# A change to a kernel

A Trainium2 kernel in raw Bass. Each change is traced through the code before it is run; then its result is given, and at the end why.

## The inputs

From the reference program:

~~~python
kernel_name = 'mk_seq_postln_d1_jaxref_r8_17b564'
~~~

The reference program's inputs, by name, type and shape:

~~~text
L0_attn_x: float32 [16, 512, 128]
L0_attn_Wz: float32 [128, 256]
L0_attn_Win: float32 [128, 648]
L0_attn_Wzg: float32 [256, 512]
L0_attn_Wout: float32 [512, 128]
L0_attn_dt_bias: float32 [8]
L0_attn_A_log: float32 [8]
L0_attn_D_param: float32 [8]
L0_ffn_P_w: float32 [64, 128]
L0_ffn_U1: float32 [12, 64]
L0_ffn_U2: float32 [12, 64]
L0_ffn_U3: float32 [12, 64]
L0_ffn_W1: float32 [12, 512, 128]
L0_ffn_W2: float32 [12, 128, 512]
L0_ffn_b2: float32 [12, 128]
~~~

## The kernel

This version passes the check below. Parts that the changes do not touch are left out, as marked.

~~~python
from contextlib import ExitStack
import numpy as np
import concourse.bass as bass
from concourse import mybir
F32 = mybir.dt.float32
F32R = mybir.dt.float32r
I32 = mybir.dt.int32
U32 = mybir.dt.uint32
ALU = mybir.AluOpType
ACT = mybir.ActivationFunctionType
AX = mybir.AxisListType
P = 128
D = 128
NB, T = 16, 512
NC = T // P
H, HD, NS = 8, 64, 64
NQ = H // 2
DI = H * HD
DZ = 2 * D
NK = DZ // P
E, TOPK = 12, 3
HID = 512
NH = HID // P
NG = E * D // T
EG = E // NG
NR = 3
WCOLS = 32
B2ROW = E * NC
LN_EPS = 1e-5
LOG_EXP = "natural_log_exp_and_others"
MIX_USES = (
    [("xT", "xT", 1), ("dwT", "dwT", 1), ("BC", "BC", 1), ("dtB", "dt_raw", 1)]
    + [(f"z{k}", "silu", k + 1) for k in range(NK)]
    + [(f"X{c}", "Xd", c + 1) for c in range(2)] + [("G", "Gm", 1), ("rates", "ends", 1), ("X2", "Xd", 3)]
    + [(f"zg{q}", "zg", q + 1) for q in range(NQ)]
    + [("X3", "Xd", 4), ("st01", "state", 2), ("st2", "state", 3)]
    + [(f"y{q}", "gated", q + 1) for q in range(NQ)]
    + [("out", "v", 1), ("lg", "lg", 1)]
)
MIX_USE = {u[0]: n for n, u in enumerate(MIX_USES)}
MIX_FIRST = (
    MIX_USES[:MIX_USE["X2"] + 1] + [("X3", "Xd", 4), ("st01", "state", 2), ("st2", "state", 3)]
# ... lines 43 to 52 stand in the diff
        self.reg, self.off = reg, off
    def prev(self):
        return Batch(self.reg, self.off - 1)
    def index(self):
        if self.reg is None:
            return self.off
        return self.reg + self.off if self.off else self.reg
# ... lines 60 to 63 left out
def layer_program(nc, x, Wz, Win, Wzg, Wout, dt_bias, A_log, D_param, P_w, U1T, U2T, U3T, W1T, W2T, b2, out):
    ctx = ExitStack()
    with ctx:
        def sb(name, shape, dt=F32):
            return ctx.enter_context(nc.sbuf_tensor(name, shape, dt))
# ... lines 69 to 73 left out
        wzg_hi, wzg_lo = sb("wzg_hi", [P, NK, DI], F32R), sb("wzg_lo", [P, NK, DI], F32R)
        wbdt = sb("wbdt", [P, NS + H])
        wout = sb("wout", [P, NQ, D])
        router = sb("router", [P, NR * E])
        b2_sb = sb("b2_sb", [P, NC, D])
# ... lines 79 to 84 left out
        xT = sb("xT", [P, T])
# ... lines 86 to 88 left out
        Xd = sb("Xd", [P, NC, DI])
# ... lines 90 to 92 left out
        S, St = sb("S", [P, NC - 1, NQ * HD]), sb("St", [P, NQ * HD])
        pw, ut = S[0:P_w.shape[0], 0, 0:D], S[0:P_w.shape[0], 0, D:2 * D]
        ctd = sb("ctd", [P, 2, T - P])
        dA_t, cum_t = sb("dA_t", [P, P]), sb("cum_t", [P, P])
        seg_b = [sb(f"seg_b{n}", [P, T]) for n in range(2)]
        zg = sb("zg", [P, NQ, T])
        dt_s = sb("dt_s", [P, 6, NC * H])
        delta, a_rows = sb("delta", [P, NC, H]), sb("a_rows", [P, H, NC])
# ... lines 101 to 104 left out
        silu = Wt[:, 0, :].rearrange("p (k t) -> p k t", k=NK)
# ... lines 106 to 110 left out
        dA_dram = nc.dram_tensor("dA_rows", (H, T), F32, kind="Internal").ap()
# ... lines 112 to 115 left out
        acc = sb("acc", [P, NC, D])
# ... lines 117 to 119 left out
        lg = fbuf[:, 3, 0:NC * NR * E].rearrange("p (g e) -> p g e", e=E)
# ... lines 121 to 127 left out
        xb = [ctx.enter_context(nc.psum_tensor(f"mix_bank{n}", [P, T], F32)) for n in range(NX)]
        hb = [ctx.enter_context(nc.psum_tensor(f"exp_bank{n}", [P, T], F32)) for n in range(NH)]
        rb = ctx.enter_context(nc.psum_tensor("turn_bank", [P, T], F32))
        unit = ctx.enter_context(nc.psum_tensor("unit_bank", [P, T], F32))
        prods = {}
        def product(name, n, step=1, start=0):
            prods[name] = Product(ctx.enter_context(nc.semaphore(name)), name, n, step, start)
        for name, n in dict(
            ps_xT=1, xT=1, xT_lo=1, ps_dtB=1, dt_raw=1, dt_v=15, dt_s=2, dt_q=1, a_split=1, ps_BC=1, BC=1,
            ps_z=NK, tanh=NK, silu=NK, silu_hi=NK, silu_lo=NK, ps_X=NC, Xd=NC, ps_zg=NQ, zg=NQ,
            ps_dA=1, dA=1, ecum=1, ps_G=1, Gm=1, ps_ends=1, ends=1, end_dt=1, Xde=NC - 1,
            ps_st=2, state=NC - 1, st_tmp=NC - 2, ctd=NQ, scan=H, G_dt=H, W=H,
            ps_yq=NQ, gated=NQ, ps_out=1, v=1,
            ln1_v=7, ln1_s=2, x1=1, ps_x1T=1, x1T=1, ps_lg=1, lg=1, rt_v=8, rt_s=1, dw=1, ps_dwT=1, dwT=1,
            xw=E, xw_hi=E + 1, xw_lo=E + 1, ps_h=E - 1, ps_h_full=NH, gelu=NH,
            gelu_hi=NH, gelu_lo=NH // 2, gelu_lo_v=NH // 2, ps_b2=1, acc=1,
            ps_y=NC * NG, comb=NC * (E + 1), ln2_v=7, ln2_s=2, o=1,
        ).items():
            product(name, n)
        product("G_skip", H, 1, 1)
        product("x_in", 1, 16)
        product("stored", 1, 16)
        product("dw_out", 1, 16)
# ... lines 151 to 161 stand in the diff
            p = prods[name]
            v = (b.off - p.start) * p.n * p.step + (p.n if k is None else k) * p.step
            seen = waited.setdefault(id(eng), {})
            if (b.reg is None and v <= 0) or seen.get(name, -10**9) >= v:
                return
            seen[name] = v
            eng.wait_ge(p.sem, v if b.reg is None else b.reg * (p.n * p.step) + v)
            if eng is SP:
                alone(SP)
        def alone(eng):
            eng.nop(nofuse=True)
        def sig(name, ins):
            p = prods[name]
            p.done += 1
            ins.then_inc(p.sem, p.step)
# ... lines 177 to 180 left out
        def mm3(ps, pairs, start=True, stop=True, before=lambda j: None):
            last = None
            n = len(pairs)
            for j, (s_hi, s_lo, m_hi, m_lo) in enumerate(pairs):
                before(j)
                nc.tensor.matmul(ps, s_hi, m_hi, start=start and j == 0, stop=False)
                nc.tensor.matmul(ps, s_hi, m_lo, start=False, stop=False)
# ... lines 188 to 221 stand in the diff
        NCAST = 7
        mix_stage = Xd[:, :, :].rearrange("p c n -> p (c n)")
        st_win, st_wz = mix_stage[:, 0:648], mix_stage[:, 648:904]
        st_wzg = Wt[:, 1, :].rearrange("p (k n) -> p k n", k=NK)
# ... lines 226 to 229 left out
        def setup(eng):
            if eng is SP:
                SP.dma_start(x_in[:, :, :], x[0].rearrange("(c p) d -> p c d", p=P)).then_inc(prods["x_in"].sem, 16)
                SP.dma_start(st_win, Win[:, :]).then_inc(sems["win"], 16)
                SP.dma_start(st_wz, Wz[:, :]).then_inc(sems["wz"], 16)
                SP.dma_start(bias_b[:, :], dt_bias.partition_broadcast(P)).then_inc(sems["decay_par"], 16)
# ... lines 236 to 242 stand in the diff
                    SP.dma_start(ut[:, r * E:(r + 1) * E], u[:, :]).then_inc(sems["small"], 16)
                load_w(SP, range(RING))
                SP.dma_start(acc[:, :, :], x_rows(Batch(None, 1))).then_inc(sems["x_first"], 16)
                SP.dma_start(wout[:, :, :], Wout.rearrange("(q p) n -> p q n", p=P)).then_inc(sems["small"], 16)
            if eng is PO:
                PO.memset(ident4[:, :], 0.0).then_inc(sems["ident"], 1)
                PO.wait_ge(sems["ident"], 1)
                PO.affine_select(out=ident4[:, :], in_=ident4[:, :], compare_op=ALU.not_equal, fill=1.0, base=0,
# ... lines 251 to 257 stand in the diff
                for m in (upper[:, :], strict):
                    PO.memset(m, 1.0).then_inc(sems["masks"], 1)
                PO.memset(dwpad[:, :, :], 0.0).then_inc(sems["masks"], 1)
                PO.iota(iota_i[:, :], pattern=[[1, E]], base=0, channel_multiplier=0).then_inc(sems["masks"], 1)
# ... lines 262 to 266 left out
            if eng is DVE:
                DVE.wait_ge(sems["win"], 16)
                DVE.wait_ge(sems["pad"], 1)
                round_rest(1, st_win[:, 0:2 * NS], wbc_hi[:, :], wbc_lo[:, :])
                DVE.tensor_copy(wbdt[:, 0:NS], st_win[:, 0:NS]).then_inc(sems["wbdt"], 1)
                DVE.tensor_copy(wbdt[:, NS:NS + H], st_win[:, 2 * NS:2 * NS + H]).then_inc(sems["wbdt"], 1)
            if eng is PE:
# ... lines 274 to 280 stand in the diff
                round_rest(2, st_wz, wz_hi[:, :], wz_lo[:, :])
                round_rest(3, st_win[:, 2 * NS + H:], wx_hi[:, :], wx_lo[:, :])
            if eng is PE:
                PE.wait_ge(sems["cast"], 1)
                PE.wait_ge(sems["wbdt"], 2)
        def setup_masks(eng):
            if eng is DVE:
# ... lines 288 to 291 left out
                DVE.tensor_copy(unit[:, :], ident4[:, :]).then_inc(sems["cast"], 1)
                DVE.wait_ge(sems["decay_par"], 48)
        def setup_zg(eng):
            if eng is AC:
                AC.wait_ge(sems["wzg"], 16)
                AC.activation(wzg_hi[:, :, :], st_wzg, ACT.Copy, scale=0.5).then_inc(sems["wzg_hi"], 1)
            if eng is DVE:
                DVE.wait_ge(sems["wzg_hi"], 1)
                DVE.scalar_tensor_tensor(wzg_lo[:, :, :], st_wzg, 0.5, wzg_hi[:, :, :].bitcast(F32),
                                         ALU.mult, ALU.subtract).then_inc(sems["cast"], 1)
                DVE.wait_ge(sems["cast"], NCAST)
        NW, RING, LATE = 2 * E, 4, 6
        N1, NHP, LO_V = 12, 2, (0, 1, 2, 3)
# ... lines 305 to 314 left out
        def w_stage(k):
            if k < N1:
                return fbuf[:, k % RING, :], sems[f"ring{k % RING}"], 16 * (k // RING + 1)
            slot = late_slot[k - N1]
            return late_stage[slot], sems[f"late{slot}"], 16 * late_slot[:k - N1 + 1].count(slot)
# ... lines 320 to 326 left out
        def rests(k):
            return sum(on_dve(j) == on_dve(k) for j in range(k + 1))
        def load_w(eng, ks):
            for k in ks:
                at, landed, n = w_stage(k)
                if eng is SP:
                    old = w_before(k)
                    if old >= 0:
                        if old >= NHP:
                            SP.wait_ge(sems["w_hi"], old - NHP + 1)
                        SP.wait_ge(sems["w_lo1" if on_dve(old) else "w_lo0"], rests(old))
                        SP.wait_ge(landed, n - 16)
                    SP.dma_start(at, w_tile(k)[0]).then_inc(landed, 16)
        def split_w(eng, ks):
            for k in ks:
                _, hi, lo = w_tile(k)
                at, landed, n = w_stage(k)
                if k < NHP:
                    if eng is DVE:
                        DVE.wait_ge(landed, n)
                        DVE.tensor_copy(hi, at).then_inc(sems["w_hi_v"], 1)
                        DVE.wait_ge(sems["w_hi_v"], k + 1)
                elif eng is AC:
                    AC.wait_ge(landed, n)
                    AC.copy(hi, at).then_inc(sems["w_hi"], 1)
                if eng is (DVE if on_dve(k) else PO):
                    if k >= NHP:
# ... lines 354 to 360 stand in the diff
            if eng in (PE, DVE, AC):
                eng.wait_ge(sems["w_lo0"], rests(N1 - 1))
                eng.wait_ge(sems["w_lo1"], len(LO_V))
                eng.wait_ge(sems["w_hi"], N1 - NHP)
        def second_weights_ready(eng):
            if eng is PE:
                PE.wait_ge(sems["b2_in"], 16 * NC)
            if eng in (PE, AC, DVE):
                eng.wait_ge(sems["w_lo0"], rests(NW - 1))
        def neg_a_ready(eng):
# ... lines 371 to 373 left out
            if eng is DVE:
                DVE.wait_ge(sems["alog"], 1)
                DVE.tensor_scalar(neg_a[:, :], neg_a[:, :], -1.0, None, ALU.mult).then_inc(sems["neg_a"], 1)
            if eng in (PO, DVE):
                eng.wait_ge(sems["neg_a"], 1)
# ... lines 379 to 394 stand in the diff
                ps = mix_bank(b, "xT")
                for c in range(NC):
                    last = PE.transpose(ps[:, tok(c)], xs[:, c, :], ident[:, :])
                sig("ps_xT", last)
            if eng is AC:
                wait(AC, "ps_xT", b)
                wait(AC, "ps_X" if early else "ps_yq", b.prev())
                if 0 in parts:
                    AC.copy(xT_hi[:, :], bank_of("xT", b)[:, :])
                if 1 in parts:
                    sig("xT", AC.copy(xT[:, :], bank_of("xT", b)[:, :]))
            if eng is DVE:
                wait(DVE, "xT", b)
                wait(DVE, "ps_X" if early else "ps_yq", b.prev())
                sig("xT_lo", DVE.tensor_tensor(xT_lo[:, :], xT[:, :], xT_hi[:, :].bitcast(F32), ALU.subtract))
        def mix_dt(eng, b):
            if eng is PE:
                wait(PE, "xT", b)
                ps = mix_bank(b, "dtB")
                for c in range(NC):
                    last = PE.matmul(ps[:, c * P:c * P + NS + H], xT[:, tok(c)], wbdt[:, :], start=True, stop=True)
                sig("ps_dtB", last)
            ps = bank_of("dtB", b)[:, :].rearrange("p (c n) -> p c n", c=NC)
            e, u, den, one, m, q = (dt_s[:, n, :] for n in range(6))
            flat = delta[:, :, :].rearrange("p c h -> p (c h)")
# ... lines 420 to 428 stand in the diff
            if eng is AC:
                if table:
                    AC.preload_act_table_set(LOG_EXP)
# ... lines 432 to 438 left out
            if eng is on:
                n = [0 if 0 in parts else 4]
# ... lines 441 to 443 left out
            if eng is on and 0 in parts:
                wait(on, "dt_raw", b)
# ... lines 446 to 470 left out
                sig("a_split", on.tensor_tensor(a_lo[:, :, :], a, a_hi[:, :, :].bitcast(F32), ALU.subtract))
        def mix_bc(eng, b):
            if eng is PE:
                wait(PE, "xT_lo", b)
                ps = mix_bank(b, "BC")
                sig("ps_BC", mm3(ps[:, :], [(wbc_hi[:, :], wbc_lo[:, :], xT_hi[:, :], xT_lo[:, :])]))
            if eng is AC:
                wait(AC, "ps_BC", b)
                wait(AC, "ps_G", b.prev())
                wait(AC, "ctd", b.prev())
                AC.copy(BT[0:NS, :], bank_of("BC", b)[0:NS, :])
                AC.copy(CT[0:NS, :], bank_of("BC", b)[NS:2 * NS, :])
                sig("BC", AC.copy(CT[NS:2 * NS, :], bank_of("BC", b)[NS:2 * NS, :]))
        def mix_load_next(eng, b):
            if eng is SP:
                wait(SP, "ps_xT", b)
                wait(SP, "x1", b)
                sig("x_in", SP.dma_start(x_in[:, :, :], x_rows(Batch(b.reg, b.off + 1))))
# ... lines 489 to 494 left out
        def mix_z(eng, b):
            for k in range(NK):
                if eng is PE:
                    wait(PE, "xT_lo", b)
                    ps = mix_bank(b, f"z{k}")
                    w = slice(k * P, (k + 1) * P)
                    sig("ps_z", mm3(ps[:, :], [(wz_hi[:, w], wz_lo[:, w], xT_hi[:, :], xT_lo[:, :])]))
                if eng is AC:
                    wait(AC, "ps_z", b, k + 1)
                    wait(AC, "ps_yq", b.prev())
                    sig("tanh", AC.activation(silu[:, k, :], bank_of(f"z{k}", b)[:, :], ACT.Tanh, scale=0.5))
                if eng is DVE:
                    wait(DVE, "tanh", b, k + 1)
                    sig("silu", DVE.scalar_tensor_tensor(silu[:, k, :], silu[:, k, :], 1.0, bank_of(f"z{k}", b)[:, :],
                                                         ALU.add, ALU.mult))
        def mix_silu_split(eng, b, on=PO):
            for k in range(NK):
                if eng is AC:
                    wait(AC, "silu", b, k + 1)
                    wait(AC, "ps_y", b.prev().prev())
                    sig("silu_hi", AC.copy(sp_hi[:, k, :], silu[:, k, :]))
                if eng is on:
                    wait(on, "silu_hi", b, k + 1)
                    sig("silu_lo", on.tensor_tensor(sp_lo[:, k, :], silu[:, k, :], sp_hi[:, k, :].bitcast(F32),
                                                    ALU.subtract))
        def mix_X(eng, b, cs, on=DVE):
            for c in cs:
                if eng is PE:
                    ps = mix_bank(b, f"X{c}")
                    sig("ps_X", mm3(ps[:, :], [(xT_hi[:, tok(c)], xT_lo[:, tok(c)], wx_hi[:, :], wx_lo[:, :])]))
                if eng is on:
                    wait(on, "ps_X", b, c + 1)
                    wait(on, "ps_yq", b.prev())
                    sig("Xd", (AC.copy if on is AC else DVE.tensor_copy)(Xd[:, c, :], bank_of(f"X{c}", b)[:, :]))
        def mix_zg(eng, b, ns=range(NQ)):
            for q in ns:
                if eng is PE:
                    wait(PE, "silu_lo", b)
                    ps = mix_bank(b, f"zg{q}")
                    w = slice(q * P, (q + 1) * P)
                    sig("ps_zg", mm3(ps[:, :], [(wzg_hi[:, k, w], wzg_lo[:, k, w], sp_hi[:, k, :], sp_lo[:, k, :])
                                                for k in range(NK)]))
                if eng is AC:
                    wait(AC, "ps_zg", b, q + 1)
                    wait(AC, "ps_out", b.prev())
                    sig("zg", AC.copy(zg[:, q, :], bank_of(f"zg{q}", b)[:, :]))
        R1 = slice(0, H * NC)
        def mix_rates(eng, b, start=True):
            if eng is PE:
                wait(PE, "a_split", b)
                ps = mix_bank(b, "rates")
                sig("ps_dA", PE.transpose(ps[R1, 0:P], a_rows[:, :, :].rearrange("p h c -> p (h c)"), ident[:, :]))
            if eng is AC:
                wait(AC, "ps_ends", b)
                wait(AC, "ecum", b.prev())
                wait(AC, "rates_out", b.prev())
                sig("dA", AC.activation(dA_t[R1, :], bank_of("rates", b)[R1, 0:P], ACT.Exp))
            if eng is DVE:
                wait(DVE, "dA", b)
                wait(DVE, "rates_out", b.prev())
                sig("ecum", DVE.tensor_tensor_scan(cum_t[R1, :], dA_t[R1, :], upper[R1, P - 1:P].to_broadcast([H * NC, P]),
                                                   1.0, ALU.mult, ALU.mult))
            if eng is SP:
                wait(SP, "dA", b)
                wait(SP, "scan", b.prev())
                sig("rates_out", SP.dma_start(dA_dram.rearrange("h (c t) -> (h c) t", t=P)[:, 1:P], dA_t[R1, 1:P]))
                wait(SP, "ecum", b)
# ... lines 562 to 569 stand in the diff
            if eng is SP:
# ... lines 571 to 577 stand in the diff
                sig(f"ctd_in{q % 2}", SP.dma_start(ctd[j * NS:(j + 1) * NS, q % 2, :],
                                                   cum_dram[2 * q + j, P:T].partition_broadcast(NS)))
        def mix_scores(eng, b):
            if eng is PE:
                wait(PE, "BC", b)
                ps = mix_bank(b, "G")
                for c in range(NC):
                    last = PE.matmul(ps[:, tok(c)], BT[:, tok(c)], CT[:, tok(c)], start=True, stop=True)
                sig("ps_G", last)
            if eng is AC:
                wait(AC, "ps_G", b)
                wait(AC, "G_dt", b.prev())
                sig("Gm", AC.copy(Gm[:, :, :].rearrange("p c t -> p (c t)"), bank_of("G", b)[:, :]))
        def mix_ends(eng, b):
            if eng is PE:
                wait(PE, "a_split", b)
# ... lines 594 to 609 left out
            if eng is PO:
# ... lines 611 to 615 left out
                for c in range(NC - 1):
                    wait(PO, "Xd", b, c + 1)
# ... lines 618 to 621 left out
        def mix_states(eng, b):
# ... lines 623 to 635 left out
            if eng is DVE:
                for c, (use, at, k) in enumerate(place):
# ... lines 638 to 642 left out
                    else:
# ... lines 644 to 648 left out
                        sig("state", DVE.tensor_tensor(S[:, c, :], St[:, :], ps, ALU.add))
        def mix_score_step(eng, b, h):
            G = Gh[h % 2]
            if eng is AC:
                wait(AC, "Gm", b)
                if h >= 2:
                    wait(AC, "W", b, h - 1)
                else:
                    wait(AC, "W", b.prev())
                for c in range(NC):
                    last = AC.activation(G[:, c, :], Gm[:, c, :], ACT.Copy, scale=delta[:, c, h:h + 1])
                sig("G_dt", last)
        def mix_score_skip(eng, b, h):
            G = Gh[h % 2]
            if eng is DVE:
# ... lines 664 to 681 stand in the diff
                sig("W", PO.tensor_tensor(W, W, Gh[h % 2][:, :, :].rearrange("p c t -> p (c t)"), ALU.mult))
        def mix_from_start(eng, b, q):
            if eng is DVE:
                wait(DVE, f"ctd_in{q % 2}", b, 2 * (q // 2 + 1))
                wait(DVE, "BC", b)
                sig("ctd", DVE.tensor_tensor(ctd[:, q % 2, :], ctd[:, q % 2, :], CT[:, P:T], ALU.mult))
        def skip_tables(eng):
            if eng is PO:
                PO.wait_ge(sems["decay_par"], 48)
                for n in range(2):
                    PO.tensor_tensor(row_b[n][:, :].rearrange("p (h t) -> p h t", h=NC),
                                     ident4[:, :].rearrange("p (h t) -> p h t", h=NC),
                                     d_b[:, n * NC:(n + 1) * NC].unsqueeze(2).to_broadcast([P, NC, P]),
                                     ALU.mult).then_inc(sems["diag"], 1)
        def mix_y_skip(eng, b, q):
            if eng is PE:
                ps = mix_bank(b, f"y{q}")
                PE.wait_ge(sems["diag"], 2)
                wait(PE, "Xd", b)
# ... lines 701 to 705 left out
        def mix_y(eng, b, q):
            if eng is PE:
                ps = mix_bank(b, f"y{q}")
                wait(PE, "W", b, 2 * q + 2)
# ... lines 710 to 727 left out
            if eng is DVE:
                wait(DVE, "ps_yq", b, q + 1)
                wait(DVE, "zg", b, q + 1)
                sig("gated", DVE.tensor_tensor(zg[:, q, :], bank_of(f"y{q}", b)[:, :], zg[:, q, :], ALU.mult))
        def mix_out(eng, b):
            if eng is PE:
                wait(PE, "gated", b)
# ... lines 735 to 781 left out
        def route_stats(eng, b, table=True):
# ... lines 783 to 788 left out
        def route_scale(eng, b):
            norm_apply(eng, b, "ln1", x_in, x1, "x1", lambda: wait(DVE, "acc", b.prev()))
        def route_transpose(eng, b):
            if eng is PE:
                wait(PE, "x1", b)
                wait(PE, "acc", b.prev())
# ... lines 795 to 801 left out
        def route_logits(eng, b, on=AC):
# ... lines 803 to 813 left out
                sig("lg", (AC.copy if on is AC else DVE.tensor_copy)(lg[:, :, :].rearrange("p (c r) e -> p c (r e)", c=NC),
                                  bank_of("lg", b)[:, :].rearrange("p (c n) -> p c n", c=NC)[:, :, 0:NR * E]))
        def route_weights(eng, b):
            NGR = NC * NR
            wide3 = [P, NGR, E]
            if eng is DVE:
                n = [0]
                wait(DVE, "lg", b)
# ... lines 822 to 853 left out
        def route_rows(eng, b):
            if eng is PE:
                wait(PE, "lg", b)
# ... lines 857 to 866 left out
            if eng is SP:
                wait(SP, "dwT", b)
# ... lines 869 to 889 left out
        def expert_split(eng, b, e, parts=(0, 1)):
# ... lines 891 to 893 left out
            for k, (n, cols) in enumerate(pieces):
                if k not in parts:
                    continue
                if eng is AC:
# ... lines 898 to 901 left out
                    elif e >= 2 and (b.reg is not None or b.off < NB - 1):
                        wait(AC, "ps_zg", Batch(b.reg, b.off + 1))
# ... lines 904 to 908 left out
        def expert_in(eng, b, e):
            if eng is PE:
                at = (e + 2) % NH
                wait(PE, "xw_lo", b, e + 2)
                for hc in range(NH):
                    if e == 0:
                        m = NC * NG - NH + hc
                        wait(PE, "comb", b.prev(), m // NG * (E + 1) + (m % NG + 1) * EG)
# ... lines 917 to 946 left out
        def expert_b2(eng, b):
            if eng is PE:
                wait(PE, "dwT", b)
                wait(PE, "xw", b)
                sig("ps_b2", PE.matmul(rb[:, :], rows[:, :], b2_sb[:, :, :].rearrange("p c d -> p (c d)"), start=True, stop=True))
            if eng is DVE:
# ... lines 953 to 955 left out
                sig("acc", DVE.tensor_tensor(acc[:, :, :], rb[:, :].rearrange("p (c d) -> p c d", c=NC), x1, ALU.add))
                wait(DVE, "acc", b)
        def expert_out(eng, b, c, gs=range(NG)):
            per = E + 1
            for g in gs:
                m = c * NG + g
                if eng is PE:
                    if m < NH:
                        wait(PE, "gelu", b, m + 1)
                    else:
                        before = m - NH
                        wait(PE, "comb", b, before // NG * per + (before % NG + 1) * EG)
# ... lines 968 to 982 left out
                            sig("comb", DVE.tensor_scalar(dst, ps, w, None, ALU.mult))
                        else:
                            sig("comb", DVE.scalar_tensor_tensor(dst, ps, w, dst, ALU.mult, ALU.add))
            if eng is DVE and NG - 1 in gs:
                wait(DVE, "comb", b, (c + 1) * per - 1)
                sig("comb", DVE.tensor_tensor(acc[:, c, :], acc[:, c, :], acc_odd[:, :], ALU.add))
# ... lines 989 to 1006 left out
        def body(eng, b, front_next, norm_before=True):
            p, nxt = b.prev(), Batch(b.reg, b.off + 1)
            ahead = [4]
# ... lines 1010 to 1015 left out
            elif eng is PE:
                wait(PE, "dwT", p)
                wait(PE, "Xd", b, 2)
            if norm_before:
                expert_prep(eng, p, 1)
            expert_in(eng, p, 0)
            if norm_before:
                mix_X(eng, b, [2])
                expert_norm_stats(eng, p.prev())
                mix_zg(eng, b)
                mix_X(eng, b, [3])
                norm_root(eng, p.prev(), "ln2")
            expert_prep(eng, p, 2)
            expert_in(eng, p, 1)
# ... lines 1030 to 1036 stand in the diff
            mix_score_step(eng, b, 1)
            e = 3
            k = N1 + LATE
            for q in range(NQ):
                mix_from_start(eng, b, q)
                if not norm_before:
                    split_w(eng, [k])
                    k += 1
                experts(eng, p, [e], ahead)
                if not norm_before and k < NW:
                    load_w(eng, [k])
                mix_score_skip(eng, b, 2 * q + 1)
                mix_decay(eng, b, 2 * q + 1)
                if q < NQ - 1:
# ... lines 1051 to 1086 left out
            if front_next:
                mix_bc(eng, nxt)
                mix_dt(eng, nxt)
            expert_out(eng, p, 3, range(0, 1))
            if front_next:
                mix_step(eng, nxt, table=False)
                mix_z(eng, nxt)
# ... lines 1094 to 1098 left out
            if front_next:
                mix_X(eng, nxt, [0, 1])
            expert_out(eng, p, 3, range(NG - 1, NG))
        def keep_busy(bank, n):
# ... lines 1103 to 1159 stand in the diff
        def start_dve(b, nxt):
            mix_x(DVE, b)
            setup_z(DVE)
            neg_a_ready(DVE)
# ... lines 1164 to 1180 stand in the diff
            mix_from_start(DVE, b, 0)
            for q in range(1, NQ):
                mix_decay(DVE, b, 2 * q)
# ... lines 1184 to 1196 stand in the diff
            route_weights(DVE, b)
            mix_rates(DVE, nxt)
            expert_row(DVE, b, 0)
            expert_row(DVE, b, 1)
            mix_states(DVE, nxt)
# ... lines 1202 to 1310 stand in the diff
            expert_prep(eng, b, 1)
            expert_in(eng, b, 0)
            expert_prep(eng, b, 2)
            expert_in(eng, b, 1)
            expert_prep(eng, b, 3)
            experts(eng, b, [2, 3], ahead)
# ... lines 1317 to 1320 left out
            experts(eng, b, [4, 5], ahead)
            expert_norm(eng, b.prev())
            experts(eng, b, range(6, E), ahead)
# ... lines 1324 to 1332 left out
        def program(eng):
# ... lines 1334 to 1351 left out
            if eng is SP:
                wait(SP, "stored", Batch(None, NB - 1))
# ... lines 1354 to 1393 left out
~~~

## The check

Each version is built for the chip and then run in the instruction-level simulator with its race detector on. The run must end, and the outputs must be finite and agree with the reference within bounds. A version can fail by a data race, a semaphore race, a deadlock, NaN or inf, wrong values, a read of memory that it has not written, or a refusal by the build. The simulator fills memory that was never written with NaN and refuses most reads of bytes that still belong to an earlier tile.

## Change 1, to the kernel above

~~~diff
--- before.py
+++ after.py
@@ -43,10 +43,13 @@
     + MIX_USES[MIX_USE["st2"] + 1:]
 )
 START_BANK = {(0, f"zg{q}"): q for q in range(4)}
+START_BANK.update({(0, f"X{c}"): c for c in range(4)})
 START_BANK.update({(0, "lg"): 2, (0, "dwT"): 3, (1, "BC"): 0, (1, "dtB"): 1, (1, "z0"): 2, (1, "z1"): 3,
-                   (1, "X0"): 0, (1, "X1"): 1})
-START_FREE = {(0, "lg"): ("silu", 1, 1), (0, "dwT"): ("silu", 1, 2), (1, "BC"): ("zg", 0, 1), (1, "dtB"): ("zg", 0, 2),
-              (1, "z0"): ("zg", 0, 3), (1, "z1"): ("zg", 0, 4), (1, "X0"): ("BC", 1, 1), (1, "X1"): ("dt_raw", 1, 1)}
+                   (1, "X0"): 0, (1, "X1"): 1, (1, "xT"): 4})
+START_FREE = {(0, f"zg{q}"): ("Xd", 0, q + 1) for q in range(4)}
+START_FREE.update({(0, "lg"): ("silu", 1, 1), (0, "dwT"): ("silu", 1, 2), (1, "BC"): ("zg", 0, 1),
+                   (1, "dtB"): ("zg", 0, 2), (1, "z0"): ("zg", 0, 3), (1, "z1"): ("zg", 0, 4),
+                   (1, "X0"): ("BC", 1, 1), (1, "X1"): ("dt_raw", 1, 1)})
 NX = 2
 class Batch:
     def __init__(self, reg, off):
@@ -151,11 +154,11 @@
         product("rates_out", 2, 16)
         for n in range(2):
             product(f"row_in{n}", E // 2, 16)
-            product(f"seg_in{n}", H // 2, 16)
+            product(f"seg_in{n}", H // 2, 16, 1)
             product(f"ctd_in{n}", NQ, 16)
         sems = {n: ctx.enter_context(nc.semaphore("set_" + n)) for n in
                 ("win", "wz", "wzg", "wbdt", "small", "decay_par", "ring0", "ring1", "ring2", "ring3",
-                 "late0", "late1", "late2", "late3", "late4", "late5", "diag", "b2_in", "x_first", "wzg_hi", "w_hi", "w_hi_v", "w_lo0", "w_lo1",
+                 "late0", "late1", "late2", "late3", "late4", "late5", "diag", "seg0", "seg1", "seg2", "seg3", "b2_zero", "b2_in", "x_first", "wzg_hi", "w_hi", "w_hi_v", "w_lo0", "w_lo1",
                  "ident", "masks", "cast", "chain", "alog", "neg_a", "ps_r", "router", "pad", "zero")}
         waited = {}
         def wait(eng, name, b, k=None):
@@ -188,34 +191,27 @@
                 last = nc.tensor.matmul(ps, s_lo, m_hi, start=False, stop=stop and j == n - 1)
             return last
         def mix_bank(b, use):
-            if b.off < 2 and b.reg is None and ((b.off, use) in START_BANK or (b.off, use) == (1, "xT")):
+            if (b.off, use) in START_BANK:
                 if (b.off, use) in START_FREE:
                     name, off, k = START_FREE[b.off, use]
                     wait(nc.tensor, name, Batch(None, off), k)
                 return bank_of(use, b)
-            uses = MIX_FIRST if first(b) else MIX_USES
-            n = [u[0] for u in uses].index(use)
-            assert n % NX == MIX_USE[use] % NX
-            if n >= NX:
-                before, owner = n - NX, b
-            else:
-                before, owner = max(m for m in range(len(MIX_USES)) if m % NX == n), b.prev()
-                uses = MIX_USES
-            name, reader, k = uses[before]
-            if b.off == 1 and owner.off == 1 and name in ("X0", "X1"):
-                owner = b.prev()
-                name, reader, k = ("out", "v", 1) if name == "X0" else (f"y{NQ - 1}", "gated", NQ)
-            if name == "dwT":
-                owner = owner.prev()
-            wait(nc.tensor, reader, owner, k)
-            return xb[n % NX]
+            n, before = MIX_USE[use] % NX, None
+            for i in range(max(b.off - 1, 0), b.off + 1):
+                for u in MIX_USES if i else MIX_FIRST:
+                    if (i, u[0]) == (b.off, use):
+                        break
+                    if MIX_USE[u[0]] % NX == n and (i, u[0]) not in START_BANK and not (i < 2 and u[0] == "dwT"):
+                        before = u, Batch(None, i)
+            if before:
+                (name, reader, k), owner = before
+                wait(nc.tensor, reader, owner.prev() if name == "dwT" else owner, k)
+            return xb[n]
         def first(b):
             return b.reg is None and b.off == 0
         def bank_of(use, b):
-            if b.reg is None and (b.off, use) in START_BANK:
-                return hb[START_BANK[b.off, use]]
-            if b.reg is None and (b.off, use) == (1, "xT"):
-                return rb
+            if (b.off, use) in START_BANK:
+                return (hb + [rb])[START_BANK[b.off, use]]
             return xb[MIX_USE[use] % NX]
         tok = lambda c: slice(c * P, (c + 1) * P)
         PE, DVE, AC, PO, SP = nc.tensor, nc.vector, nc.scalar, nc.gpsimd, nc.sync
@@ -236,7 +232,7 @@
                 SP.dma_start(neg_a[:, :], A_log.partition_broadcast(P)).then_inc(sems["decay_par"], 16)
                 SP.dma_start(d_b[:, :], D_param.partition_broadcast(P)).then_inc(sems["decay_par"], 16)
                 SP.dma_start(st_wzg, Wzg.rearrange("(k p) n -> p k n", p=P)).then_inc(sems["wzg"], 16)
-                SP.wait_ge(sems["pad"], 6)
+                SP.wait_ge(sems["pad"], 5)
                 SP.dma_start(dA_dram.rearrange("h (c t) -> (h c) t", t=P), cum_t[0:H * NC, :]).then_inc(sems["zero"], 16)
                 SP.dma_start(pw, P_w[:, :]).then_inc(sems["small"], 16)
                 for r, u in enumerate((U1T, U2T, U3T)):
@@ -251,7 +247,6 @@
                                  pattern=[[0, NC], [-1, P]], channel_multiplier=1).then_inc(sems["ident"], 1)
                 PO.memset(wbdt[:, :], 0.0).then_inc(sems["pad"], 1)
                 PO.memset(ut, 0.0).then_inc(sems["pad"], 1)
-                PO.memset(b2_sb[:, :], 0.0).then_inc(sems["pad"], 1)
                 PO.memset(rows[:, :], 0.0).then_inc(sems["pad"], 1)
                 PO.memset(BT[:, :], 0.0).then_inc(sems["pad"], 1)
                 PO.memset(cum_t[:, :], 0.0).then_inc(sems["pad"], 1)
@@ -274,7 +269,7 @@
                 PE.wait_ge(sems["ident"], 2)
             if eng is AC:
                 AC.preload_act_table_set(LOG_EXP)
-                AC.wait_ge(sems["pad"], 6)
+                AC.wait_ge(sems["pad"], 5)
         def setup_z(eng):
             if eng is DVE:
                 DVE.wait_ge(sems["wz"], 16)
@@ -354,7 +349,11 @@
                         eng.wait_ge(sems["w_hi"], k - NHP + 1)
                     eng.tensor_tensor(lo, at, hi.bitcast(F32), ALU.subtract).then_inc(sems["w_lo1" if on_dve(k) else "w_lo0"], 1)
         def load_b2(eng):
+            if eng is PO:
+                wait(PO, "scan", Batch(None, 0))
+                PO.memset(b2_sb[:, :, :], 0.0).then_inc(sems["b2_zero"], 1)
             if eng is SP:
+                SP.wait_ge(sems["b2_zero"], 1)
                 for c in range(NC):
                     SP.dma_start(b2_sb[B2ROW + c:B2ROW + E * NC:NC, c, :], b2[:, :]).then_inc(sems["b2_in"], 16)
         def first_weights_ready(eng):
@@ -379,16 +378,16 @@
         def router_product(eng):
             if eng is PE:
                 PE.wait_ge(sems["small"], 16 * 5)
-                PE.wait_ge(sems["pad"], 6)
-                PE.matmul(rb[:, 0:NR * E], pw, ut[:, 0:NR * E], start=True, stop=True).then_inc(sems["ps_r"], 1)
+                PE.wait_ge(sems["pad"], 5)
+                wait(PE, "Xd", Batch(None, 0), 1)
+                PE.matmul(hb[0][:, 0:NR * E], pw, ut[:, 0:NR * E], start=True, stop=True).then_inc(sems["ps_r"], 1)
             if eng is DVE:
                 DVE.wait_ge(sems["ps_r"], 1)
-                DVE.tensor_copy(router[:, :], rb[:, 0:NR * E]).then_inc(sems["router"], 1)
+                DVE.tensor_copy(router[:, :], hb[0][:, 0:NR * E]).then_inc(sems["router"], 1)
         def mix_x(eng, b, early=False, parts=(0, 1)):
             if eng is PE:
                 if early:
                     PE.wait_ge(sems["x_first"], 16)
-                    PE.wait_ge(sems["router"], 1)
                 else:
                     wait(PE, "x_in", b)
                 xs = acc if early else x_in
@@ -420,9 +419,12 @@
             if eng is AC:
                 wait(AC, "ps_dtB", b)
                 wait(AC, "ps_st", b.prev())
+                wait(AC, "G_dt", b.prev())
+                if first(b):
+                    sig("dt_raw", AC.copy(delta[:, :, :], ps[:, :, NS:NS + H]))
                 AC.copy(B_tok[:, :, :], ps[:, :, 0:NS])
-                wait(AC, "G_dt", b.prev())
-                sig("dt_raw", AC.copy(delta[:, :, :], ps[:, :, NS:NS + H]))
+                if not first(b):
+                    sig("dt_raw", AC.copy(delta[:, :, :], ps[:, :, NS:NS + H]))
         def mix_step(eng, b, on=PO, table=True, parts=(0, 1)):
             e, u, den, one, m, q = (dt_s[:, n, :] for n in range(6))
             flat = delta[:, :, :].rearrange("p c h -> p (c h)")
@@ -562,8 +564,8 @@
                 wait(SP, "ctd", b.prev())
                 sig("rates_out", SP.dma_start(cum_dram.rearrange("h (c t) -> (h c) t", t=P), cum_t[R1, :]))
                 wait(SP, "rates_out", b)
-                seg_row(b, 0)
-                seg_row(b, 1)
+                for h in range(2):
+                    seg_row(b, h)
                 if start:
                     start_rows(eng, b)
         def start_rows(eng, b):
@@ -571,7 +573,10 @@
                 start_row(b, 0)
                 start_row(b, 1)
         def seg_row(b, h):
-            sig(f"seg_in{h % 2}", SP.dma_start(seg_b[h % 2][:, :], dA_dram[h].partition_broadcast(P)))
+            if first(b):
+                SP.dma_start(first_seg[h % 4], dA_dram[h].partition_broadcast(P)).then_inc(sems[f"seg{h % 4}"], 16)
+            else:
+                sig(f"seg_in{h % 2}", SP.dma_start(seg_b[h % 2][:, :], dA_dram[h].partition_broadcast(P)))
         def start_row(b, q):
             wait(SP, "ps_yq", b if q >= 2 else b.prev(), q - 1 if q >= 2 else None)
             for j in range(2):
@@ -664,18 +669,24 @@
                 wait(DVE, "G_dt", b, h + 1)
                 flat = G[:, :, :].rearrange("p c t -> p (c t)")
                 sig("G_skip", DVE.scalar_tensor_tensor(flat, unit[:, :], d_b[:, h:h + 1], flat, ALU.mult, ALU.add))
+        first_seg = [seg_b[0][:, :], seg_b[1][:, :], acc[:, :, :].rearrange("p c d -> p (c d)"),
+                     b2_sb[:, :, :].rearrange("p c d -> p (c d)")]
         def mix_decay(eng, b, h):
             q, j = divmod(h, 2)
             W = Wt[:, q % 2, j * T:(j + 1) * T]
             if eng is DVE:
-                wait(DVE, f"seg_in{h % 2}", b, h // 2 + 1)
+                if first(b):
+                    DVE.wait_ge(sems[f"seg{h % 4}"], 16 * (h // 4 + 1))
+                else:
+                    wait(DVE, f"seg_in{h % 2}", b, h // 2 + 1)
                 wait(DVE, "ps_st", b)
                 if q >= 2:
                     wait(DVE, "ps_yq", b, q - 1)
-                sig("scan", DVE.tensor_tensor_scan(W, seg_b[h % 2][:, :], unit[:, :], 0.0, ALU.mult, ALU.add))
-            if eng is SP and h + 2 < H:
+                sig("scan", DVE.tensor_tensor_scan(W, first_seg[h % 4] if first(b) else seg_b[h % 2][:, :], unit[:, :], 0.0, ALU.mult, ALU.add))
+            ahead = 4 if first(b) else 2
+            if eng is SP and h + ahead < H:
                 wait(SP, "scan", b, h + 1)
-                seg_row(b, h + 2)
+                seg_row(b, h + ahead)
             if eng is PO:
                 wait(PO, "scan", b, h + 1)
                 wait(PO, "G_dt" if first(b) else "G_skip", b, h + 1)
@@ -1030,7 +1041,14 @@
             expert_prep(eng, p, 3)
             if norm_before:
                 mix_states(eng, b)
+            else:
+                split_w(eng, range(N1 + 4, N1 + 6))
+                if eng is AC:
+                    AC.wait_ge(sems["w_lo0"], rests(N1 + 4))
             mix_score_step(eng, b, 0)
+            if eng is SP and not norm_before:
+                SP.wait_ge(sems["w_lo0"], rests(N1 + 5))
+                mix_load_next(eng, p)
             experts(eng, p, [2], ahead)
             mix_score_skip(eng, b, 0)
             mix_decay(eng, b, 0)
@@ -1103,57 +1121,60 @@
             for _ in range(n):
                 PE.matmul(bank[:, 0:P], ident[:, :], ident[:, :], start=True, stop=True)
         def start_pe(b, nxt):
-            keep_busy(hb[3], 4)
+            keep_busy(rb, 4)
             mix_x(PE, b)
-            keep_busy(hb[3], 4)
+            keep_busy(rb, 6)
+            PE.wait_ge(sems["wbdt"], 2)
+            mix_dt(PE, b)
             setup_z(PE)
             mix_bc(PE, b)
-            mix_dt(PE, b)
             PE.wait_ge(sems["cast"], 3)
             mix_z(PE, b)
-            keep_busy(hb[3], 9)
             mix_X(PE, b, range(2))
             mix_scores(PE, b)
-            keep_busy(hb[3], 5)
+            mix_X(PE, b, [2])
             PE.wait_ge(sems["masks"], 6)
             PE.wait_ge(sems["cast"], 4)
             mix_rates(PE, b)
             mix_ends(PE, b)
-            mix_X(PE, b, range(2, 4))
+            mix_X(PE, b, [3])
+            mix_x(PE, nxt, True)
             router_product(PE)
-            keep_busy(hb[3], 4)
+            wait(PE, "xT", nxt)
+            keep_busy(rb, 8)
             mix_states(PE, b)
+            PE.wait_ge(sems["router"], 1)
             PE.wait_ge(sems["cast"], NCAST)
-            mix_zg(PE, b, range(3))
+            mix_zg(PE, b, range(2))
             mix_y_skip(PE, b, 0)
             mix_y(PE, b, 0)
-            mix_zg(PE, b, [3])
-            mix_x(PE, nxt, True)
+            mix_zg(PE, b, range(2, 4))
             mix_y_skip(PE, b, 1)
             mix_y(PE, b, 1)
+            mix_dt(PE, nxt)
             mix_bc(PE, nxt)
             mix_y_skip(PE, b, 2)
             mix_y(PE, b, 2)
-            mix_dt(PE, nxt)
+            mix_z(PE, nxt)
             mix_y_skip(PE, b, 3)
-            mix_z(PE, nxt)
             mix_y(PE, b, 3)
+            keep_busy(rb, 6)
             mix_out(PE, b)
             mix_X(PE, nxt, range(2))
             mix_scores(PE, nxt)
-            wait(PE, "Xd", nxt, 2)
-            keep_busy(hb[1], 10)
+            wait(PE, "silu", nxt)
+            keep_busy(hb[3], 12)
             route_transpose(PE, b)
             route_logits(PE, b)
             mix_rates(PE, nxt)
             mix_ends(PE, nxt)
             mix_X(PE, nxt, [2])
-            keep_busy(hb[1], 6)
             mix_zg(PE, nxt, range(2))
+            keep_busy(hb[3], 4)
             route_rows(PE, b)
             mix_zg(PE, nxt, range(2, 4))
             mix_X(PE, nxt, [3])
-            keep_busy(hb[1], 10)
+            keep_busy(hb[1], 6)
             mix_states(PE, nxt)
             keep_busy(hb[1], 10)
             first_weights_ready(PE)
@@ -1164,17 +1185,17 @@
             setup_masks(DVE)
             split_w(DVE, range(0, 2))
             mix_step(DVE, b)
+            mix_X(DVE, b, [0])
             mix_z(DVE, b)
-            split_w(DVE, [2])
-            mix_X(DVE, b, [0])
-            split_w(DVE, [3])
             mix_X(DVE, b, [1])
             mix_silu_split(DVE, b, on=DVE)
             DVE.wait_ge(sems["zero"], 16)
             mix_rates(DVE, b)
             setup_zg(DVE)
             mix_X(DVE, b, range(2, 4))
+            split_w(DVE, range(2, 4))
             router_product(DVE)
+            mix_x(DVE, nxt, True)
             mix_decay(DVE, b, 0)
             mix_decay(DVE, b, 1)
             mix_states(DVE, b)
@@ -1184,13 +1205,11 @@
                 mix_decay(DVE, b, 2 * q + 1)
                 mix_from_start(DVE, b, q)
                 mix_y(DVE, b, q - 1)
-                if q == 1:
-                    mix_x(DVE, nxt, True)
             mix_y(DVE, b, NQ - 1)
+            mix_step(DVE, nxt)
             mix_z(DVE, nxt)
             mix_out(DVE, b)
             route_stats(DVE, b)
-            mix_step(DVE, nxt)
             first_weights_ready(DVE)
             route_scale(DVE, b)
             route_logits(DVE, b, on=DVE)
@@ -1202,109 +1221,116 @@
         def start_act(b, nxt):
             mix_x(AC, b)
             neg_a_ready(AC)
-            mix_bc(AC, b)
             mix_dt(AC, b)
             setup_zg(AC)
-            split_w(AC, range(2, 4))
             mix_step(AC, b, table=False)
+            mix_bc(AC, b)
             mix_z(AC, b)
-            mix_silu_split(AC, b, on=DVE)
             AC.preload_act_table_set(LOG_EXP)
-            split_w(AC, range(4, 6))
-            mix_scores(AC, b)
-            wait(AC, "a_split", b)
-            mix_score_step(AC, b, 0)
             mix_rates(AC, b)
             mix_ends(AC, b)
+            mix_silu_split(AC, b, on=DVE)
+            mix_scores(AC, b)
+            split_w(AC, range(2, 4))
+            mix_score_step(AC, b, 0)
+            mix_x(AC, nxt, True)
             mix_score_step(AC, b, 1)
-            split_w(AC, range(6, 8))
+            split_w(AC, range(4, 6))
             mix_zg(AC, b, range(2))
             mix_score_step(AC, b, 2)
-            mix_zg(AC, b, [2])
             mix_score_step(AC, b, 3)
+            mix_zg(AC, b, range(2, 4))
+            split_w(AC, [6])
+            mix_score_step(AC, b, 4)
+            split_w(AC, [7])
+            mix_score_step(AC, b, 5)
             split_w(AC, [8])
-            mix_zg(AC, b, [3])
-            mix_score_step(AC, b, 4)
-            mix_x(AC, nxt, True)
-            mix_score_step(AC, b, 5)
+            mix_score_step(AC, b, 6)
             split_w(AC, [9])
-            mix_score_step(AC, b, 6)
-            split_w(AC, [10])
             mix_score_step(AC, b, 7)
             mix_dt(AC, nxt)
+            split_w(AC, [10])
+            mix_step(AC, nxt, table=False)
+            mix_bc(AC, nxt)
             split_w(AC, [11])
-            mix_bc(AC, nxt)
             mix_z(AC, nxt)
             AC.preload_act_table_set(LOG_EXP)
-            split_w(AC, range(N1, N1 + 2))
-            mix_step(AC, nxt, table=False)
+            mix_silu_split(AC, nxt)
             mix_X(AC, nxt, [0], on=AC)
             route_stats(AC, b, table=False)
             mix_X(AC, nxt, [1], on=AC)
             mix_scores(AC, nxt)
             first_weights_ready(AC)
+            split_w(AC, range(N1, N1 + 2))
             route_transpose(AC, b)
-            mix_silu_split(AC, nxt)
             mix_rates(AC, nxt)
             mix_ends(AC, nxt)
+            mix_X(AC, nxt, [2], on=AC)
             route_weights(AC, b)
-            mix_X(AC, nxt, [2], on=AC)
             mix_zg(AC, nxt, range(1))
             route_rows(AC, b)
             mix_zg(AC, nxt, range(1, 4))
             mix_X(AC, nxt, [3], on=AC)
-            split_w(AC, range(N1 + 2, N1 + LATE))
+            split_w(AC, range(N1 + 2, N1 + 4))
             expert_split(AC, b, 0)
             expert_split(AC, b, 1)
         def start_pool(b, nxt):
             neg_a_ready(PO)
             mix_step(PO, b)
             skip_tables(PO)
+            mix_ends(PO, b)
             split_w(PO, range(4, 6))
-            mix_ends(PO, b)
-            split_w(PO, range(6, 8))
             for q in range(NQ):
                 mix_decay(PO, b, 2 * q)
                 mix_decay(PO, b, 2 * q + 1)
-                split_w(PO, [8 + q])
+                if q > 0:
+                    split_w(PO, [5 + q])
+            split_w(PO, [9])
             mix_step(PO, nxt, parts=[0])
+            split_w(PO, [10])
+            mix_step(PO, nxt, parts=[1])
+            split_w(PO, [11])
+            load_b2(PO)
+            mix_silu_split(PO, nxt)
+            wait(PO, "lg", b)
             split_w(PO, range(N1, N1 + 2))
-            mix_step(PO, nxt, parts=[1])
-            mix_silu_split(PO, nxt)
             wait(PO, "dwr", b)
             mix_ends(PO, nxt)
-            split_w(PO, range(N1 + 2, N1 + LATE))
+            split_w(PO, range(N1 + 2, N1 + 4))
             expert_split(PO, b, 0)
             expert_split(PO, b, 1)
         def start_sp(b, nxt):
-            load_w(SP, range(RING, RING + 4))
+            load_w(SP, range(RING, RING + 2))
             SP.wait_ge(sems["zero"], 16)
-            mix_rates(SP, b)
-            load_w(SP, range(8, 10))
-            for q in range(NQ):
-                for h in (2 * q, 2 * q + 1):
-                    mix_decay(SP, b, h)
-                if q < 2:
-                    load_w(SP, [10 + q])
-                    mix_y(SP, b, q)
+            mix_rates(SP, b, start=False)
+            seg_row(b, 3)
+            start_rows(SP, b)
             wait(SP, "ps_xT", nxt)
-            load_w(SP, [N1])
+            seg_row(b, 2)
+            load_w(SP, range(6, 8))
+            for h in range(2):
+                mix_decay(SP, b, h)
+            load_w(SP, [8])
+            mix_decay(SP, b, 2)
+            mix_y(SP, b, 0)
+            load_w(SP, [9])
+            mix_decay(SP, b, 3)
+            mix_y(SP, b, 1)
+            load_w(SP, range(10, 12))
             wait(SP, "scan", b)
-            load_w(SP, range(N1 + 1, N1 + 3))
+            load_w(SP, range(N1, N1 + 3))
             wait(SP, "W", b)
             load_w(SP, range(N1 + 3, N1 + 5))
             load_b2(SP)
             wait(SP, "x1", b)
             load_w(SP, [N1 + 5])
-            load_w(SP, [N1 + LATE])
             route_rows(SP, b)
             expert_row(SP, b, 0)
             expert_row(SP, b, 1)
+            load_w(SP, [N1 + LATE])
             SP.wait_ge(sems["w_lo0"], rests(N1 + 2))
             mix_rates(SP, nxt, start=False)
             start_rows(SP, nxt)
-            SP.wait_ge(sems["w_lo0"], rests(N1 + LATE - 1))
-            mix_load_next(SP, b)
         def mixture_alone(eng, b):
             ahead = [4]
             expert_split(eng, b, 0, [1])
~~~

### Trace

1. The diff in order.
 - Tables: batch-0 X0–X3 go to hb[0..3], zg q waits for Xd q+1, and (1,"xT") becomes entry 4, rb.
 - `seg_in` gets start 1. Semaphores seg0–3 and b2_zero are new.
 - `mix_bank` and `bank_of` are rewritten.
 - pad waits drop from 6 to 5. The b2_sb memset moves into `load_b2`.
 - The router product moves from rb to hb[0].
 - Batch-0 `dt_raw` is signalled before the B_tok copy.
 - Batch-0 seg rows use four buffers: seg_b0, seg_b1, acc, b2_sb.
 - The body takes over the splits of tiles 16 and 17 and the x_in load.
 - The queues of PE, DVE, AC, PO and SP are reordered.

2. pad count. The memsets were wbdt, ut, b2_sb, rows, BT, cum_t: six, now five. All three waits of 6 became 5, and DVE's wait of 1 still covers wbdt, the first. Closed.

3. b2_sb. Is it zero around the b2 rows? PO waits for `scan` of batch 0 (all 8), memsets, and increments b2_zero. SP waits for 1, then writes rows 48+c to 95 in steps of 4. Row 3's DMA lands before scan 4 and row 7's before scan 8, so the memset follows both. PE reads b2_sb only in `expert_b2`. Closed on the SP side by `SP.wait_ge(sems["b2_zero"], 1)`.

4. acc as seg buffer 2. The x_first DMA fills it and the transposes of batch 1 read it. SP does `wait(SP, "ps_xT", nxt)` before `seg_row(b, 2)`. Row 6 is issued from `mix_decay(SP, b, 2)` after scan 3. Late tile 12, formerly loaded right after ps_xT, now loads after `wait(SP, "scan", b)`, so it is safe even if its stage is acc.

5. Seg counts. Row h uses seg(h%4): rows 0–3 reach 16, rows 4–7 reach 32, and DVE waits 16*(h//4+1). Row h+4 is issued only after scan h+1, so increments of one semaphore never overlap. For batch 1, seg_in gives (1-1)*64+16k, which matches a semaphore with no batch-0 increments. All eight rows are issued: 0, 1, 3, 2, then 4–7.

6. Bank ownership, batch 0 (NX=2). dtB (index 3) finds no earlier owner. BC waits for xT. z0 waits for BC, z1 for dt_raw. G (8) waits for silu 1 and rates (9) for silu 2, because X0 and X1 are excluded. st01 waits for Gm, st2 for ends, y0 for state 2, y1 for state 3, out for gated 3.
 Batch 1: G waits for v of batch 0, rates for gated 4, X2 for Gm, zg0 for ends, zg1 for Xd 3. For (2,"dtB") the dwT owner is moved back one batch. These owners agree with PE's order.

7. Does signalling dt_raw early free xb[1] while AC still reads it for B_tok? z1 (index 5) waits for dt_raw alone on its own account. PE issues z0 first, and z0's bank waits for BC. AC signals BC in `mix_bc`, after `mix_dt`, and the Trainium skill's PSUM page gives ScalarE a strict FIFO. So BC implies that the B_tok copy is done, and later PE reads of B_tok are covered too. Closed.

8. hb and rb. The router product waits for Xd 1 before writing hb[0]. PE then waits for router before zg0. `keep_busy(rb, 8)` follows `wait(PE, "xT", nxt)`, a signal after both AC copies from rb. `keep_busy(hb[3], 12)` follows silu of batch 1, the last reader of z1. The explicit wait for Xd 2 before hb[1] padding is gone. However, zg1 of batch 1 waits for Xd 3 of that batch before `keep_busy(hb[1], 6)`. Closed.

9. Removed `wait(AC, "a_split", b)`: does score step 0 read unfinished delta? AC's `mix_rates` now stands earlier and waits for ps_ends, and PE issues ends only after a_split. The order is transitive.

10. Staging in Xd. Xd chunk 0 overwrites st_win. DVE's X0 copy waits for ps_X 1, which PE issues after `cast` 3. dtB before `setup_z(PE)` has its own wbdt wait of 2. AC's new xT writes wait for all four ps_X, queued after every PE read of xT_hi or xT for batch 0.

11. Deadlock in the weight ring. SP's loads 6 and 7 need DVE rests 2 and 3, which follow X3 and need AC casts placed before score step 0. Load 8 needs PO rest 4, before PO's decays, with its AC cast after step 1. Loads 10 and 11 need rests 6 and 7, after decays 3 and 5. By then SP has issued rows 4–7 and ctd row 3. AC cast 6 precedes step 4, cast 7 precedes step 5, cast 8 precedes step 6. PO's order (decay 3, rest 6, decay 5, rest 7) never needs a later AC entry. PO reaches `load_b2` after rest 11, which needs nothing behind SP's wait. No cycle.

12. Batch-0 DVE and AC. DVE's silu split waits for silu_hi, now behind AC rates and ends. Those need ps_ends, hence a_split and silu 2. DVE finishes z before that split. PE's z for batch 1 stands ahead of y3, while tanh waits for ps_yq 4. PE does not wait for tanh before y3. No cycle.

13. Tiles 16 and 17. Their splits move into the body. AC waits for rests(16) before score step 0 overwrites G. SP waits for rests(17), the old value of N1+LATE-1, before loading x_in. The late-stage addresses are left out, but these two guards stand before those writes. The load of tile 18 moves later only.

14. The dropped `b.reg is None` tests. A register batch with offset 0 or 1 would now hit START_BANK, and owners would be `Batch(None, i)`. The lines of `program` that make the batches are left out. The `seen` cache compares v without the register, which suits an unrolled program. No printed line shows a register batch, so this stays a residual risk.

15. Weighing: counts, banks and queue orders close. The riskiest new access is AC's late B_tok read of xb[1], closed by z0's wait for BC. A dynamic loop in hidden lines would be a bank race, but nothing printed establishes one. The forecast is a pass.

Verdict before the run: it passes the check (chance of passing: 73 in 100).

### Result

The version passed the check.

## Why change 1 passed

A near version failed with a data race:

~~~text
PsumBankConflict: PSUM bank conflict (core 0): Activation READ(exp_bank3) and the earlier DVE READ(exp_bank3) both use PSUM bank 5, partitions 0-31, and nothing orders them: the earlier instruction is DVE instruction #248 and engine Activation is only synchronized with DVE instructions through #241.
[cut]
~~~

From that version to this one:

~~~diff
--- before.py
+++ after.py
@@ -46,5 +46,5 @@
 START_BANK.update({(0, f"X{c}"): c for c in range(4)})
 START_BANK.update({(0, "lg"): 2, (0, "dwT"): 3, (1, "BC"): 0, (1, "dtB"): 1, (1, "z0"): 2, (1, "z1"): 3,
-                   (1, "X0"): 0, (1, "X1"): 1, (1, "xT"): 4, (1, "dwT"): 3})
+                   (1, "X0"): 0, (1, "X1"): 1, (1, "xT"): 4})
 START_FREE = {(0, f"zg{q}"): ("Xd", 0, q + 1) for q in range(4)}
 START_FREE.update({(0, "lg"): ("silu", 1, 1), (0, "dwT"): ("silu", 1, 2), (1, "BC"): ("zg", 0, 1),
@@ -202,5 +202,5 @@
                     if (i, u[0]) == (b.off, use):
                         break
-                    if MIX_USE[u[0]] % NX == n and (i, u[0]) not in START_BANK:
+                    if MIX_USE[u[0]] % NX == n and (i, u[0]) not in START_BANK and not (i < 2 and u[0] == "dwT"):
                         before = u, Batch(None, i)
             if before:
~~~

The easiest place to break was where each batch's `dwT` lives. The rewritten `mix_bank` sends any key found in `START_BANK` to an `exp_bank` (or, for entry 4, to `turn_bank`), and waits only if `START_FREE` names the key.

The near version held `(1, "dwT"): 3`, so `bank_of` returned `hb[3]` for that key. `bank_of` then gave AC's `dwT` read that bank, with no wait for DVE's last read of it. DVE also reads `hb[3]`. The message reports an Activation read of `exp_bank3` against the earlier DVE instruction #248, with Activation synchronized only through #241. The pair is likely the AC read in the `dwT` path against a DVE read of an expert or mixer product. The `mix_bank` call in `route_rows` is left out, so the exact uses are not pinned.

This version drops that key. `(1, "dwT")` falls back to `xb[1]`, since `MIX_USE["dwT"]` is 1. The owner search gains `not (i < 2 and u[0] == "dwT")`, which keeps the `dwT` entry of list 1 from counting as an owner of `xb[1]` now that its key is gone (the entry of list 0 is already excluded by its key). Batch 1's rates therefore waits for `gated` 4 of batch 0. Without the clause it would wait for batch 0's `dwT`, which PE produces later in `route_rows(PE, b)` (not run).

The deciding rule is in the message and on the PSUM page: two engines on one bank and quadrant must be ordered, reads against reads included.

The trace in hindsight. The forecast was right. Step 6 decided it. Its owners recount correctly: batch 0 dtB finds none, and batch 1 rates gets `gated` 4. Both depend on leaving `dwT` out of the search, the first through the key `(0, "dwT")` and the second through the new clause, which the step used without naming. It never asked where batch 1's `dwT` goes or why `START_BANK` lacks that key, so the place the near version broke was covered only in part.

Step 7's chain through z0's wait for BC recounts correctly.

Steps 4 and 13 touched left-out stage addresses, and step 14 guessed about register batches. The pass settles these doubts for the simulator run only, and nothing about a chip.

To carry over. When a table that assigns PSUM banks is also used to leave uses out of an owner search, check each added or missing key for both effects: which bank the use gets, and which wait frees that bank from its last reader on every engine.
